# A change to a kernel

A Trainium2 kernel in raw Bass for eight cores. Each change is traced through the code before it is run; then its result is given, and at the end why.

## The inputs

From the reference program:

~~~python
kernel_name = 'mk_prb_d1_jaxref_2048_58958e'
def setup_inputs(seed: int = 0):
    np.random.seed(seed)
    _w = jnp.asarray
    def _L0_attn_setup():
        import jax, jax.numpy as jnp
        import numpy as np
        H = 64
        P = 64
        HID = 2048
        N = 128
        G_ = 1
        LC = 256
        K = 4
        INTER = 2 * HID
        CONV_DIM = INTER + 2 * G_ * N
        PROJ = INTER + CONV_DIM + H
        EPS = 1e-05
        def segment_sum(x):
            T = x.shape[-1]
            xe = jnp.broadcast_to(x[..., None], x.shape + (T,))
            mask_lo = jnp.tril(jnp.ones((T, T), dtype=bool), -1)
            xe = jnp.where(mask_lo, xe, 0.0)
            seg = jnp.cumsum(xe, axis=-2)
            mask = jnp.tril(jnp.ones((T, T), dtype=bool), 0)
            return jnp.where(mask, seg, -jnp.inf)
        key = jax.random.key(seed)
        ks = jax.random.split(key, 4)
        B, S = (4, 1024)
        return {'hidden_states': jax.random.normal(ks[0], (B, S, HID), jnp.float32), 'in_proj_w': jax.random.normal(ks[1], (HID, PROJ), jnp.float32) * 0.02, 'in_proj_b': jnp.zeros((PROJ,), jnp.float32), 'conv_w': jax.random.normal(ks[2], (CONV_DIM, K), jnp.float32) * 0.2, 'dt_bias': jnp.ones((H,), jnp.float32), 'A_log': jnp.log(jnp.arange(1, H + 1, dtype=jnp.float32)), 'D': jnp.ones((H,), jnp.float32), 'norm_weight': jnp.ones((INTER,), jnp.float32), 'out_proj_w': jax.random.normal(ks[3], (INTER, HID), jnp.float32) * 0.02, 'out_proj_b': jnp.zeros((HID,), jnp.float32)}
    _L0_attn_in = _L0_attn_setup()
    def _L0_ffn_setup():
        import jax, jax.numpy as jnp
        import numpy as np
        E, TOPK, H, I = (8, 2, 2048, 4096)
        SOFTCAP = 30.0
        key = jax.random.key(seed)
        ks = jax.random.split(key, 5)
        s = 1.0 / np.sqrt(H)
        si = 1.0 / np.sqrt(I)
        return {'hidden_states': jax.random.normal(ks[0], (4, 2048, H), jnp.float32), 'w_gate': jax.random.normal(ks[1], (H, E), jnp.float32) * s, 'w1': jax.random.normal(ks[2], (E, H, I), jnp.float32) * s, 'w3': jax.random.normal(ks[3], (E, H, I), jnp.float32) * s, 'w2': jax.random.normal(ks[4], (E, I, H), jnp.float32) * si}
    _L0_ffn_in = _L0_ffn_setup()
    _d = {
        "L0_attn_hidden_states": _L0_attn_in["hidden_states"],
        "L0_attn_in_proj_w": _L0_attn_in["in_proj_w"],
        "L0_attn_in_proj_b": _L0_attn_in["in_proj_b"],
        "L0_attn_conv_w": _L0_attn_in["conv_w"],
        "L0_attn_dt_bias": _L0_attn_in["dt_bias"],
        "L0_attn_A_log": _L0_attn_in["A_log"],
        "L0_attn_D": _L0_attn_in["D"],
        "L0_attn_norm_weight": _L0_attn_in["norm_weight"],
        "L0_attn_out_proj_w": _L0_attn_in["out_proj_w"],
        "L0_attn_out_proj_b": _L0_attn_in["out_proj_b"],
        "L0_ffn_w_gate": _L0_ffn_in["w_gate"],
        "L0_ffn_w1": _L0_ffn_in["w1"],
        "L0_ffn_w3": _L0_ffn_in["w3"],
        "L0_ffn_w2": _L0_ffn_in["w2"],
    }
    _x0 = _d["L0_attn_hidden_states"]
    _d["L0_attn_hidden_states"] = jax.random.normal(jax.random.fold_in(jax.random.key(seed), 1), (4, 2048, 2048), dtype=_x0.dtype)
    del _x0
    return _d
~~~

## The kernel

This version passes the check below. Parts that the changes do not touch are left out, as marked.

~~~python
import numpy as np
from collections import namedtuple
from contextlib import ExitStack
import concourse.bacc as bacc
import concourse.bass as bass
import concourse.mybir as mybir
from concourse.bass_utils import run_bass_kernel_spmd
F32 = mybir.dt.float32
BF16 = mybir.dt.bfloat16
I32 = mybir.dt.int32
ALU = mybir.AluOpType
AF = mybir.ActivationFunctionType
AX = mybir.AxisListType
D = 2048
TPC = 1024
# ... lines 16 to 20 left out
NK = 16
NFT = 32
EPS = 1e-5
# ... lines 24 to 34 stand in the diff
    for main in range(2):
        jobs.append(Job("dt", main, 0, 0, 0, None, None))
# ... lines 37 to 44 left out
        for ft in range(NFT):
            jobs.append(Job("hs", main, ft, u, 2, q, s))
            u, q, s = u + 2, q + 1, s + 1
    for ft in range(NFT):
        jobs.append(Job("gate", 1, ft, u, 2, None, s))
        u, s = u + 2, s + 1
    return jobs
# ... lines 52 to 57 stand in the diff
    def mark(self, inst):
        inst.then_inc(self.sem, 1)
# ... lines 60 to 65 left out
def build_nc():
# ... lines 67 to 69 left out
        return nc.dram_tensor(name, list(shape), F32, kind="ExternalInput").ap()
    def dint(name, shape, dtype):
        return nc.dram_tensor(name, list(shape), dtype, kind="Internal").ap()
# ... lines 73 to 75 left out
    wa_dt = din("wa_dt", (128, NK * 64))
# ... lines 77 to 104 left out
    hs_d = dint("hs_d", (NFT, 128, TPC), BF16)
    sg_d = dint("sg_d", (NFT, 128, TPC), BF16)
# ... lines 107 to 114 left out
    def sems(name, n):
        return [sem(f"{name}{i}") for i in range(n)]
    id128b = sbt("id128b", (128, 128), BF16)
    id128fs = sbt("id128fs", (128, 128))
# ... lines 119 to 124 left out
    rtc = sbt("rtc", (128, 112))
# ... lines 126 to 129 left out
    sb_bg = sbt("sb_bg", (128, NFT))
# ... lines 131 to 146 left out
    slotT = sbt("slotT", (128, NTILE, 4))
    tokI = sbt("tokI", (128, NTILE), I32)
    destI = sbt("destI", (128, 4 * NTILE), I32)
    gateS = sbt("gateS", (128, NTILE))
# ... lines 151 to 153 left out
    def sf(o, n, parts=128):
        return mem.ap()[0:parts, o:o + n]
    def sb(o, n, parts=128):
        return mem.ap().bitcast(BF16)[0:parts, 2 * o:2 * o + n]
# ... lines 158 to 169 left out
    rts = [sf(49152 + i * 64, 64) for i in range(16)]
    rmaskb = sb(50176, 64)
    whT = sf(25088, 512)
    bTh = sb(25600, TPC)
    hswh = [sb(26112 + i * 2048, 4096) for i in range(2)]
    xb = [sf(30208 + i * 1028, 1027) for i in range(2)]
# ... lines 176 to 198 stand in the diff
    sbf = [[sb(o + c * 256, 512) for c in range(8)] for o in (8192, 29696)]
    hsw = [sb(10240 + i * 256, 512) for i in range(4)]
    sst = [sf(11264 + i * 512, 512) for i in range(2)]
    stmp = sf(14336, 512)
    eax = [sf(14848 + i * 512, 512) for i in range(2)]
    hsT = [sb(24576 + i * 2048, 4096) for i in range(2)]
# ... lines 205 to 216 left out
    def psf(i, n=512, p=128):
        return psb[i].ap()[0:p, 0:n]
# ... lines 219 to 222 left out
    ln_ld, xn_st = sems("ln_ld", 3), sems("xn_st", 2)
    ln_va, ln_sq, ln_sc, ln_nrm, ln_tr, ln_ev3, ln_ev4 = (sem(n) for n in (
        "ln_va", "ln_sq", "ln_sc", "ln_nrm", "ln_tr", "ln_ev3", "ln_ev4"))
# ... lines 226 to 232 stand in the diff
        sem(n) for n in ("sc_ac", "sc_df", "sc_ex", "sc_w", "tm_tr", "tm_ev", "bt_tr", "bt_ev",
                         "ht_tr", "tw_ev", "u0_mm", "s0_ev"))
    ap_rdy, ap_ld, g_mm, g_ev, dc_mm, dc_ev = (sem(n) for n in (
        "ap_rdy", "ap_ld", "g_mm", "g_ev", "dc_mm", "dc_ev"))
    sv_st, sv_ld = sem("sv_st"), sem("sv_ld")
    hg_ld, sg_ld = sems("hg_ld", 2), sems("sg_ld", 2)
# ... lines 239 to 245 left out
    wo_ld, xr_ld, o_st = sems("wo_ld", 4), sems("xr_ld", 2), sems("o_st", 2)
    xz_rdy = sem("xz_rdy")
    fw_ld, xg_ld, sc_st = sems("fw_ld", RING), sems("xg_ld", 3), sems("sc_st", 2)
    ti_tr, ti_ev6, ti_ev7, fa_mm, fa_act, fa_ev, fb_mm, fb_ev, to_tr, to_ev = (
        sem(n) for n in ("ti_tr", "ti_ev6", "ti_ev7", "fa_mm", "fa_act", "fa_ev",
                         "fb_mm", "fb_ev", "to_tr", "to_ev"))
# ... lines 252 to 261 stand in the diff
        for dst, src in [
            (convw, conv_w_t), (sb_ba, ba_conv), (sb_badt, ba_dtc), (sb_bg, bg_t),
            (sb_dtb, dt_bias), (aneg, a_log), (sb_dexp, d_exp), (sb_nw, nw_t), (sb_hm, hmask),
            (id128fs, id128f), (id64fs, id64f), (rtc, rtc_in),
        ]:
            sp_.dma_start(out=dst, in_=src).then_inc(cs_ld, 16)
        for i in range(16):
            if i >= 3:
                sp_.wait_ge(ln_nrm, i - 2)
# ... lines 271 to 273 left out
            if i == 2:
                sp_.dma_start(out=tab_d, in_=tab_in).then_inc(tb_in, 16)
            if 2 <= i <= 9:
                sp_.wait_ge(ln_nrm, i - 1)
                sp_.dma_start(out=xn_d[(i - 2) * 128:(i - 1) * 128, :], in_=ln_bf[i % 2]
                              ).then_inc(xn_st[i % 2], 16)
        sp_.wait_ge(tb_sc, 256)
        with nc.allow_non_contiguous_dma(reason="16-byte records"):
            sp_.dma_start(out=slotT, in_=tab_d.rearrange("(t p) f -> p t f", p=128)
                          ).then_inc(tb_ld, 16)
        sp_.wait_ge(ap_rdy, 1)
        for i in range(3):
            for hh in range(2):
                sp_.dma_start(out=apart[hh][i * 32:(i + 1) * 32, :],
                              in_=a16[i][hh * 32:(hh + 1) * 32, :]).then_inc(ap_ld, 16)
# ... lines 289 to 295 stand in the diff
                sp_.wait_ge(bt_ev, 2)
# ... lines 297 to 315 stand in the diff
                sp_.wait_ge(xg_rdy, 8 * (g - 1))
            sp_.dma_start(out=hsg[g % 2].rearrange("p (f t) -> p f t", f=4),
                          in_=hs_d[4 * g:4 * g + 4, :, :].rearrange("f p t -> p f t")
                          ).then_inc(hg_ld[g % 2], 16)
            sp_.dma_start(out=sgg[g % 2].rearrange("p (f t) -> p f t", f=4),
                          in_=sg_d[4 * g:4 * g + 4, :, :].rearrange("f p t -> p f t")
                          ).then_inc(sg_ld[g % 2], 16)
        sp_.wait_ge(xg_rdy, 64)
        sp_.wait_ge(sc_st[0], 32 * NTILE)
        sp_.wait_ge(sc_st[1], 32 * NTILE)
        sp_.dma_start(out=bo_s, in_=bo_b).then_inc(bo_ld, 16)
        for n in range(34):
            if n >= 2:
                m = n - 2
                sp_.wait_ge(op_ev, m + 1)
# ... lines 331 to 333 left out
            if n < 32:
                rows, cols = (n % 8) * 128, slice((n // 8) * 512, (n // 8 + 1) * 512)
                for dst, src in ((xr, x_main[rows:rows + 128, cols]),
                                 (ya, y2_d[rows:rows + 128, cols]),
                                 (yb, y2_d[TPC + rows:TPC + rows + 128, cols])):
                    sp_.dma_start(out=dst[n % 2], in_=src).then_inc(xr_ld[n % 2], 16)
        sp_.wait_ge(o_st[0], 256)
        sp_.wait_ge(o_st[1], 256)
    def gpsimd_program(gp):
# ... lines 343 to 361 stand in the diff
                for j in range(16):
                    gp.indirect_dma_start(
# ... lines 364 to 376 stand in the diff
                if s < 32:
                    w_rows = (w1_rows, w3_rows)[d]
                    j = s
                else:
                    w_rows = w2_rows
                    j = (s - 32) * 2 + d
                gp.indirect_dma_start(
                    out=ring[n % RING][:, d * 2048:(d + 1) * 2048], out_offset=None,
                    in_=w_rows,
                    in_offset=bass.IndirectOffsetOnAxis(ap=widx[:, r * 32 + j:r * 32 + j + 1],
                                                        axis=0)).then_inc(fw_ld[n % RING], 16)
        def gather(r, t):
            n = TB0[r] + t
            if n >= 3:
                gp.wait_ge(ti_tr, 2 * (n - 2))
            gp.indirect_dma_start(
                out=xgs[n % 3], out_offset=None, in_=xn_d,
                in_offset=bass.IndirectOffsetOnAxis(ap=tokI[:, n:n + 1], axis=0),
                bounds_check=TPC - 1, oob_is_err=False).then_inc(xg_ld[n % 3], 16)
        def scatter(r, c):
            gp.wait_ge(to_ev, TO0[r] + 4 * (c + 1) * NTG[r])
            for t in range(NBT[r]):
                n = TB0[r] + t
                gp.indirect_dma_start(
# ... lines 401 to 441 stand in the diff
            n = 7 * g + c
            gp.wait_ge(hx_ev, 4 * g + c // 2 + 1)
            if n >= 4:
                gp.wait_ge(us_mm, n - 3)
            gp.tensor_tensor(hsw[n % 4].rearrange("p (h d) -> p h d", h=8),
# ... lines 447 to 450 left out
        def decay(g, c):
            n = 7 * g + c
            if n >= 1:
                gp.wait_ge(ss_rdy, n)
# ... lines 455 to 460 left out
        gp.wait_ge(sv_ld, 16)
# ... lines 462 to 465 left out
        for u in range(64):
# ... lines 467 to 476 left out
            gp.wait_ge(y1_rdy, u + 1)
            gp.wait_ge(yt_rdy, u + 1)
            gp.tensor_tensor(yt[u % 2], yt[u % 2], y1[u % 2], op=ALU.add).then_inc(ys_rdy, 1)
        gp.wait_ge(xg_rdy, 64)
        gp.wait_ge(ss_mm, 64)
        for dc in range(4):
            if dc >= 2:
                gp.wait_ge(op_mm, 8 * (dc - 1))
# ... lines 485 to 487 left out
    def tensor_program(pe):
# ... lines 489 to 515 left out
        pe.wait_ge(ln_ev3, 16)
        pe.wait_ge(ln_ev4, 16)
# ... lines 518 to 525 stand in the diff
                    pe.wait_ge(tm_ev, 1)
                for hf in range(2):
                    for k in range(NK):
                        m = pe.matmul(psf(6 + hf, 512, 64), w[:, k * 64:(k + 1) * 64],
                                      xs[k][:, hf * 512:(hf + 1) * 512],
                                      start=(k == 0), stop=(k == NK - 1))
                    m.then_inc(dt_mm, 1)
                return
# ... lines 534 to 543 stand in the diff
            pe.wait_ge(st_rdy, ft + 1)
            if ft >= 2:
# ... lines 546 to 550 left out
        def halo_state(g):
# ... lines 552 to 558 left out
            m.then_inc(u0_mm, 1)
# ... lines 560 to 570 left out
        for ft in range(2, NFT):
# ... lines 572 to 598 left out
                          bch[:, c * 128:(c + 1) * 128], cm[:, c * 128:(c + 1) * 128],
                          start=True, stop=True)
# ... lines 601 to 607 stand in the diff
        for r in range(8):
            for h in range(NPS[r]):
# ... lines 610 to 616 stand in the diff
        pe.wait_ge(tm_ev, 3)
# ... lines 618 to 625 stand in the diff
                for g in range(2):
                    if n >= 1:
                        pe.wait_ge((ti_ev6, ti_ev7)[g], n)
                    for j in range(8):
                        k = g * 8 + j
                        m = pe.transpose(psh(6 + g)[:, j * 128:(j + 1) * 128],
                                         xgs[n % 3][:, k * 128:(k + 1) * 128], id128b)
                    m.then_inc(ti_tr, 1)
        def rows_out(r, dt_i):
            pe.wait_ge(fb_ev, FB0[r] + (dt_i + 1) * NPS[r])
            for g in range(NTG[r]):
                n = TO0[r] + dt_i * NTG[r] + g
                if n >= 2:
# ... lines 639 to 681 stand in the diff
                                      start=(it == 0), stop=(it == NFT - 1))
# ... lines 683 to 688 stand in the diff
            if u >= 1:
                pe.wait_ge(er_act, 2 * u)
                pe.wait_ge(ea_act, u)
            h0 = 8 * g + 2 * j
            a_t = sk.apart[h0 // 32][:, hf * 512:(hf + 1) * 512]
# ... lines 694 to 722 left out
        def squares(u):
            hf = (u % 8) // 4
            pe.wait_ge(sq_rdy, u + 1)
            for c in range(4):
                m = pe.matmul(psf(7)[:, hf * 4 + c:hf * 4 + c + 1],
# ... lines 728 to 735 stand in the diff
            hs_rows(0, cc)
        for c in range(6):
            state_in(0, c)
        for u in range(64):
            g, k = u // 8, u % 8
            hf, j = k // 4, k % 4
# ... lines 742 to 750 left out
            pe.wait_ge(sb_rdy, 8 * g + hf * 4 + 4)
# ... lines 752 to 785 left out
    def scalar_program(ac):
# ... lines 787 to 789 left out
        for i in range(18):
            if i < 16:
                ls = lnst[:, (i % 2) * 4:(i % 2) * 4 + 4]
                ac.wait_ge(ln_va, i + 1)
                ac.activation(ls[:, 2:3], ls[:, 1:2], AF.Sqrt, bias=epsc).then_inc(ln_sq, 1)
            if 1 <= i <= 16:
# ... lines 796 to 802 left out
                ac.activation(ln_bf[t % 2], ln_x[t % 3], AF.Identity, scale=ls[:, 2:3],
                              bias=ls[:, 3:4]).then_inc(ln_nrm, 1)
# ... lines 805 to 817 left out
        def softplus(main):
            ac.wait_ge(dt_mm, 2 * main + 2)
# ... lines 820 to 825 left out
            ac.activation(dtv, dtv, AF.Ln, bias=1.0).then_inc(dt_ln, 1)
        def evict(job):
            ct, b = job.ft, job.q % 2
            if job.q >= 2:
                old = CONVS[job.q - 2]
                ac.wait_ge(cv_rdy, job.q - 1)
                if old.kind == "hs":
                    ac.wait_ge(st_rdy, old.s + 1)
# ... lines 834 to 840 stand in the diff
                ac.activation(acc[b][:, hf * 512:(hf + 1) * 512], ps, AF.Identity,
                              bias=w3ba[:, ct:ct + 1], scale=convw[:, ct * 4 + 3:ct * 4 + 4]
                              ).then_inc(pj_ev, 1)
        def stage_free(s):
            if s >= 3 + NFT:
                ac.wait_ge(st_sp[s % 3], 16 * spills(s - 3))
            elif s >= 3:
                ac.wait_ge(ht_tr, s - 2)
        def silu(job):
            ac.wait_ge(cv_rdy, job.q + 1)
            if job.kind == "hs":
                stage_free(job.s)
                ac.activation(st[job.s % 3], acc[job.q % 2], AF.Silu).then_inc(st_rdy, 1)
            elif job.kind == "B":
                if job.main:
                    ac.wait_ge(bt_tr, 1)
                ac.activation(bch, acc[job.q % 2], AF.Silu).then_inc(bc_rdy, 1)
            else:
                ac.activation(cm, acc[job.q % 2], AF.Silu).then_inc(bc_rdy, 1)
        def halo_state(g):
            ac.wait_ge(u0_mm, g + 1)
# ... lines 862 to 866 left out
        ac.wait_ge(pj_mm, JOBS[2].u0 + 1)
        ac.wait_ge(cs_dv, 2)
        ac.activation(prev3[:, 99:102], psf(JOBS[2].u0 % 3)[:, 61:64], AF.Identity, scale=sb_hm,
                      bias=bah).then_inc(pj_ev, 1)
        ac.wait_ge(sc_df, 1)
        ac.activation(wex, tmpd, AF.Exp).then_inc(sc_ex, 1)
        for ft in range(NFT):
            evict(JOBS[3 + ft])
            silu(JOBS[3 + ft - 1] if ft else JOBS[1])
            if ft == 1:
                ac.wait_ge(bt_tr, 1)
                ac.activation(bTh, psh(3), AF.Identity).then_inc(bt_ev, 1)
# ... lines 879 to 883 left out
        evict(JOBS[37])
        halo_state(7)
        silu(JOBS[36])
        ac.wait_ge(sc_df, 2)
        ac.activation(dtv, dtp, AF.Ln)
# ... lines 889 to 939 stand in the diff
            for hh in range(2):
                ac.wait_ge(sa_mm, 3 * u + hh + 1)
                if u >= 2:
                    ac.wait_ge(mt_rdy, 2 * (u - 2) + hh + 1)
                for c4 in range(4):
                    q = (hf * 4 + c4) * 64 + h0 + hh
                    e = ac.activation(eb[u % 2][hh][:, c4 * 128:(c4 + 1) * 128],
                                      psf(hh)[:, c4 * 128:(c4 + 1) * 128], AF.Exp,
                                      bias=sk.ebT[:, q:q + 1])
# ... lines 949 to 957 left out
        def state_copy(g, c):
# ... lines 959 to 963 left out
            if g == 1 and c == 0:
                ac.wait_ge(sc_st[0], 32 * NTILE)
            ac.activation(sbf[g % 2][c], s_in, AF.Identity).then_inc(sb_rdy, 1)
        def square(u):
            g, hf, j = u // 8, (u % 8) // 4, u % 4
# ... lines 969 to 993 left out
        ac.activation(rstd, psf(7, 8), AF.Sqrt, bias=epsc, scale=1.0 / INTER).then_inc(rs_act, 1)
    def vector_program(ve):
# ... lines 996 to 1002 left out
        ve.tensor_tensor(sb_badt, sb_badt, sb_dtb, op=ALU.add)
# ... lines 1004 to 1018 left out
        def router_choice():
# ... lines 1020 to 1031 left out
            ve.tensor_tensor(rmaskb, oh1, oh2, op=ALU.add).then_inc(rt_mask, 1)
# ... lines 1033 to 1131 left out
        def conv(job):
            b, ct = job.q % 2, job.ft
            ve.wait_ge(pj_ev, job.u0 + 2)
            pv = prev3[:, ct * 3:ct * 3 + 3]
            if job.main:
                own.step(ve.tensor_copy(xb[b][:, 0:3], pv))
            else:
                own.mark(ve.tensor_scalar(pv, xb[b][:, 1024:1027], sb_hm, None, op0=ALU.mult))
            for k in range(3):
                c = ve.scalar_tensor_tensor(acc[b], xb[b][:, k:k + 1024],
                                            convw[:, ct * 4 + k:ct * 4 + k + 1], acc[b],
                                            op0=ALU.mult, op1=ALU.add)
                if k < 2:
                    own.step(c)
            c.then_inc(cv_rdy, 1)
        def halo_rows(ft):
            g = ft // 4
            ve.wait_ge(ht_tr, ft + 1)
            if g >= 2 and ft % 4 == 0:
                ve.wait_ge(u0_mm, g - 1)
# ... lines 1152 to 1158 left out
        own.step(ve.tensor_scalar(tmpd, dtp, aneg, None, op0=ALU.mult))
# ... lines 1160 to 1165 left out
        ve.tensor_tensor(wex, wex, dtp, op=ALU.mult).then_inc(sc_w, 1)
# ... lines 1167 to 1171 left out
        for ft in range(2, NFT):
# ... lines 1173 to 1177 left out
        own.mark(ve.tensor_scalar(tmpd, dtp, aneg, None, op0=ALU.mult))
        own.step(ve.memset(wex, 1.0))
        own.step(ve.memset(ones_c[:, :, 0], 0.0))
        own.step(ve.tensor_tensor_scan(acum, wex, tmpd, 0.0, op0=ALU.mult, op1=ALU.add))
# ... lines 1182 to 1185 left out
        conv(JOBS[36])
        halo_rows(31)
        own.step(ve.tensor_copy(a16[0], acum))
        own.step(ve.tensor_tensor(tmp2, acum, a16[0], op=ALU.subtract))
        own.step(ve.tensor_copy(a16[1], tmp2))
# ... lines 1191 to 1196 stand in the diff
        own.mark(ve.tensor_tensor(wex, wex, dtp, op=ALU.mult))
        own.settle()
# ... lines 1199 to 1202 left out
        conv(JOBS[38])
        conv(JOBS[39])
        ve.wait_ge(tm_tr, 2)
        ve.tensor_copy(ebT, psf(6)).then_inc(tm_ev, 1)
        ve.tensor_copy(wT, psf(7)).then_inc(tm_ev, 1)
# ... lines 1208 to 1242 stand in the diff
                ve.wait_ge(to_tr, n + 1)
                ve.tensor_tensor(
                    rows[:, t0:t1_, (dt_i % 4) * 128:(dt_i % 4 + 1) * 128],
                    psf(6 + n % 2, (t1_ - t0) * 128).rearrange("p (t d) -> p t d", d=128),
# ... lines 1247 to 1266 stand in the diff
            ve.wait_ge(dk_rdy, n + 1)
            if 8 * g + c >= 1:
                ve.wait_ge(sb_rdy, 8 * g + c)
            ve.tensor_tensor(sst[(c + 1) % 2], stmp, psf(6), op=ALU.add).then_inc(ss_rdy, 1)
        def gate(u):
            g, hf, j = u // 8, (u % 8) // 4, u % 4
# ... lines 1273 to 1280 left out
        ve.wait_ge(sc_st[0], 32 * NTILE)
        ve.wait_ge(sc_st[1], 32 * NTILE)
        for c in range(6):
            state_sum(0, c)
        for u in range(64):
            g, k = u // 8, u % 8
            hf, j = k // 4, k % 4
# ... lines 1288 to 1303 left out
            ve.scalar_tensor_tensor(y1[u % 2], hsg[g % 2][:, j * 1024 + hf * 512:][:, 0:512],
                                    sb_dexp[:, 4 * g + j:4 * g + j + 1], psf(3),
                                    op0=ALU.mult, op1=ALU.add).then_inc(y1_rdy, 1)
# ... lines 1307 to 1310 left out
        for n in range(32):
# ... lines 1312 to 1321 left out
            ve.tensor_tensor(ob[n % 2], ob[n % 2], yb[n % 2], op=ALU.add).then_inc(op_ev, 1)
# ... lines 1323 to 1330 left out
def _prep_static(inputs):
# ... lines 1332 to 1369 left out
    d["id64f"] = np.eye(64, dtype=f)
    d["sel_in"] = W(np.concatenate([np.eye(32, dtype=f)] * 3 + [np.zeros((32, 32), f)], axis=0))
    d["mask_in"] = W(np.where(np.arange(128)[None, :] >= np.arange(128)[:, None], 0.0, -1.0e30)
                     .astype(f))
    d["tri_in"] = np.triu(np.ones((128, 128), f), 1)
# ... lines 1375 to 1381 stand in the diff
    rtc[:, 48:56] = rtc[:, 40:48]
    rtc[:, 56:64] = rtc[:, 40:48] + TPC
    rtc[:, 64:96] = np.arange(32)[None, :] * 128 + np.arange(128)[:, None]
    d["rtc_in"] = rtc
    tab = np.zeros((NTILE, 128, 4), f)
# ... lines 1387 to 1408 left out
~~~

## The check

Each version is built for the chip and then run in the instruction-level simulator with its race detector on. The run must end, and the outputs must be finite and agree with the reference within bounds. A version can fail by a data race, a semaphore race, a deadlock, NaN or inf, wrong values, a read of memory that it has not written, or a refusal by the build. The simulator fills memory that was never written with NaN and refuses most reads of bytes that still belong to an earlier tile. The race detector takes semaphore waits and drains, with what follows from them, as order. Queue order serves between TensorE's matmuls and transposes, except in the row-tile case below; on another engine it does not order a compute instruction's write after an earlier compute instruction's read, whatever the distance. It also counts as data races, when nothing orders them, two engines on one PSUM bank and 32-partition quadrant, reads included; two matmuls from different row tiles of one tiling mode into one bank and quadrant; and two Pool instructions in which different Q7 cores both read or both write the same 16 partitions, the cores being counted from each operand's start partition. A wait on an engine's compute instruction covers its earlier compute instructions. Most reads of SBUF or PSUM bytes last written under another tensor's name are refused, padding included.

## Change 1, to the kernel above

~~~diff
--- before.py
+++ after.py
@@ -24,11 +24,17 @@
 NBT = [8, 8, 6, 4, 4, 3, 3, 2]
 NSP = 3
 HBT = [4, 4, 3]
-TB0 = [sum(NBT[:r]) for r in range(9)]
-NTILE = TB0[8]
+NTILE = sum(NBT)
+ORDER = [3, 4, 5, 6, 0, 1, 2, 7]
+NSMALL = 4
 EW = [128 * (HBT[r] if r < NSP else NBT[r]) for r in range(8)]
 NPS = [2 if r < NSP else 1 for r in range(8)]
 RING = 6
+def before(r, count):
+    return sum(count[q] for q in ORDER[:ORDER.index(r)])
+def small(r):
+    return ORDER.index(r) < NSMALL
+TB0 = [before(r, NBT) for r in range(8)]
 Job = namedtuple("Job", "kind main ft u0 nu q s")
 def projection_jobs():
     jobs, u, q, s = [], 0, 0, 0
@@ -52,6 +58,9 @@
 JOBS = projection_jobs()
 CONVS = [job for job in JOBS if job.q is not None]
 WR = 6
+N2, NPRE = 38, 44
+SLOT_OF = {n: (n - NPRE + 1) * 176 // (len(JOBS) - NPRE) - 1 for n in range(NPRE, len(JOBS))}
+JOB_AT = {slot: n for n, slot in SLOT_OF.items()}
 class Own:
     def __init__(self, eng, sem):
         self.eng, self.sem, self.n = eng, sem, 0
@@ -176,23 +185,35 @@
     acc = [sf(32264 + i * 1024, 1024) for i in range(2)]
     st = [sb(34312 + i * 512, TPC) for i in range(3)]
     wring = [sb(35848 + i * 1024, 2048) for i in range(WR)]
+    def w_buf(n):
+        return wring[n % WR] if n < N2 else wring[(n - N2) % 2]
     bch = sb(41992, TPC)
     dtp, dtv, acum, wex, tmpd = (sf(42504 + i * 1024, 1024, 64) for i in range(5))
     tmp2 = sf(47624, 1024, 64)
     a16 = [sb(48648 + i * 512, TPC, 64) for i in range(3)]
-    xg_t = sb(0, 16384)
-    hT_t = sb(8192, 32768)
-    yTb = [sf(24576 + i * 1024, 1024) for i in range(2)]
+    yT_large = [sf(24576 + i * 1024, 1024) for i in range(2)]
+    yT_small = [sf(20480 + i * 512, 512) for i in range(2)]
     xgs = [sb(26624 + i * 1024, 2048) for i in range(3)]
-    rowsb = [sf(29696 + i * 4096, 4096) for i in range(2)]
-    s1b = [sb(37888 + i * 256, 512) for i in range(2)]
-    ring = [sb(38400 + (i + 2) % RING * 2048, 4096) for i in range(RING)]
+    rows_large = [sf(29696 + i * 4096, 4096) for i in range(2)]
+    rows_small = [sf(21504 + i * 2048, 2048) for i in range(2)]
+    s1_large = [sb(37888 + i * 256, 512) for i in range(2)]
+    s1_small = [sb(25600 + i * 256, 512) for i in range(2)]
+    ring = [sb(38400 + i * 2048, 4096) for i in range(RING)]
+    def xg_half(r, b):
+        w = EW[r] * NPS[r]
+        return sb((8192 if small(r) else 0) + b * 4 * w, 8 * w)
     def xg(r, k):
         w = EW[r] * NPS[r]
-        return xg_t[:, k * w:(k + 1) * w]
+        return sb((8192 if small(r) else 0) + k * w // 2, w)
     def h_tile(r, it):
         w = EW[r] * NPS[r]
-        return hT_t[:, it * w:(it + 1) * w]
+        return sb((12288 if small(r) else 8192) + it * w // 2, w)
+    def yTb(r, b):
+        return (yT_small if small(r) else yT_large)[b]
+    def rowsb(r, b):
+        return (rows_small if small(r) else rows_large)[b]
+    def s1b(r, b):
+        return (s1_small if small(r) else s1_large)[b]
     eb = [[sf((i * 2 + j) * 512, 512) for j in range(2)] for i in range(2)]
     hsg = [sb(2048, 4096), sb(12288, 4096)]
     sgg = [sb(4096, 4096), sb(6144, 4096)]
@@ -226,7 +247,7 @@
     rt_mm, rt_th, rt_mx, rt_ex, rt_mask, rt_cnt, rt_rec = (sem(n) for n in (
         "rt_mm", "rt_th", "rt_mx", "rt_ex", "rt_mask", "rt_cnt", "rt_rec"))
     tb_sc, tb_ld, tb_idx = (sem(n) for n in ("tb_sc", "tb_ld", "tb_idx"))
-    wr_ld, st_sp = sems("wr_ld", WR), sems("st_sp", 3)
+    wr_ld, wr2_ld, st_sp = sems("wr_ld", WR), sems("wr2_ld", 2), sems("st_sp", 3)
     dt_mm, dt_ln, dt_rdy, pj_mm, pj_ev, cv_rdy, bc_rdy, st_rdy = (sem(n) for n in (
         "dt_mm", "dt_ln", "dt_rdy", "pj_mm", "pj_ev", "cv_rdy", "bc_rdy", "st_rdy"))
     sc_ac, sc_df, sc_ex, sc_w, tm_tr, tm_ev, bt_tr, bt_ev, ht_tr, tw_ev, u0_mm, s0_ev = (
@@ -252,10 +273,20 @@
     dv_own, ac_own, gp_own = sem("dv_own"), sem("ac_own"), sem("gp_own")
     NCS = 12
     NTG = [(NBT[r] + 3) // 4 for r in range(8)]
-    TO0 = [16 * sum(NTG[:r]) for r in range(9)]
-    FP0 = [32 * sum(NPS[:r]) for r in range(9)]
-    FB0 = [16 * sum(NPS[:r]) for r in range(9)]
+    TO0 = [16 * before(r, NTG) for r in range(8)]
+    FP0 = [32 * before(r, NPS) for r in range(8)]
+    FB0 = [16 * before(r, NPS) for r in range(8)]
+    TO_ALL, FB_ALL = 16 * sum(NTG), 16 * sum(NPS)
     NU = JOBS[-1].u0 + 2
+    U2 = JOBS[N2].u0
+    def pj_bank(u):
+        return u % 3 if u < U2 else u % 2
+    def pairs(r):
+        return 2 if small(r) else 3
+    def pair_bank(r, q):
+        return 2 + 2 * (q % 2) if small(r) else 2 * (q % 3)
+    def down_bank(r, q):
+        return 2 + q % 4 if small(r) else q % 6
     def spills(s):
         return len([i for i in range(NFT, s + 1) if i % 3 == s % 3])
     def sync_program(sp_):
@@ -289,7 +320,14 @@
         for job in JOBS:
             if job.s is None or not job.main:
                 continue
-            if job.kind == "gate" and job.ft == 0:
+            if job.kind == "hs":
+                sp_.wait_ge(st_rdy, job.s + 1)
+                dst = hs_d[job.ft, :, :]
+            else:
+                sp_.wait_ge(pj_ev, job.u0 + 2)
+                dst = sg_d[job.ft, :, :]
+            sp_.dma_start(out=dst, in_=st[job.s % 3]).then_inc(st_sp[job.s % 3], 16)
+            if job.kind == "hs" and job.ft == 1:
                 sp_.wait_ge(s0_ev, 8)
                 sp_.wait_ge(ap_ld, 96)
                 sp_.wait_ge(tm_ev, 3)
@@ -297,19 +335,12 @@
                 sp_.wait_ge(g_ev, 2)
                 sp_.wait_ge(dc_ev, 1)
                 sp_.dma_start(out=sv_d, in_=kept_p).then_inc(sv_st, 16)
-            if job.kind == "hs":
-                sp_.wait_ge(st_rdy, job.s + 1)
-                dst = hs_d[job.ft, :, :]
-            else:
-                sp_.wait_ge(pj_ev, job.u0 + 2)
-                dst = sg_d[job.ft, :, :]
-            sp_.dma_start(out=dst, in_=st[job.s % 3]).then_inc(st_sp[job.s % 3], 16)
         sp_.wait_ge(sv_st, 16)
         for b in range(3):
             sp_.wait_ge(st_sp[b], 16 * spills(93 + b))
         sp_.wait_ge(fb_mm, FB0[7])
-        sp_.wait_ge(ti_ev6, TB0[8])
-        sp_.wait_ge(ti_ev7, TB0[8])
+        sp_.wait_ge(ti_ev6, NTILE)
+        sp_.wait_ge(ti_ev7, NTILE)
         sp_.dma_start(out=kept_s, in_=sv_d).then_inc(sv_ld, 16)
         for g in range(8):
             if g >= 2:
@@ -343,19 +374,22 @@
         for dst, src in [(id128b, id128f), (sb_wg, wg_t), (trib, tri_in), (selb, sel_in),
                          (maskb, mask_in)]:
             gp.dma_start(out=dst, in_=src).then_inc(cg_ld, 16)
-        for n, job in enumerate(JOBS):
+        def job_weights(n):
+            job = JOBS[n]
             if n >= WR:
-                old = JOBS[n - WR]
+                old = JOBS[n - (WR if n < N2 else 2)]
                 if old.kind == "dt":
                     gp.wait_ge(dt_mm, 2 * old.main + 2)
                 else:
                     gp.wait_ge(pj_mm, old.u0 + old.nu)
+            ld = wr_ld[n % WR] if n < N2 else wr2_ld[(n - N2) % 2]
             if job.kind == "dt":
-                gp.dma_start(out=wring[n % WR][:, 0:1024], in_=wa_dt).then_inc(wr_ld[n % WR], 16)
+                gp.dma_start(out=w_buf(n)[:, 0:1024], in_=wa_dt).then_inc(ld, 16)
             else:
                 w_hbm = wb_t if job.kind == "gate" else wa_t
-                gp.dma_start(out=wring[n % WR], in_=w_hbm[job.ft, :, :]
-                             ).then_inc(wr_ld[n % WR], 16)
+                gp.dma_start(out=w_buf(n), in_=w_hbm[job.ft, :, :]).then_inc(ld, 16)
+        for n in range(N2 + 2):
+            job_weights(n)
             if n == WR - 1:
                 gp.wait_ge(tb_in, 16)
                 gp.wait_ge(rt_rec, 1)
@@ -364,13 +398,13 @@
                         out=tab_d, out_offset=bass.IndirectOffsetOnAxis(ap=sidx[:, j:j + 1], axis=0),
                         in_=rec[:, j, :], in_offset=None).then_inc(tb_sc, 16)
         def ring_free(n):
-            r, s = n // 48, n % 48
+            r, s = ORDER[n // 48], n % 48
             if s < 32:
                 gp.wait_ge(fa_mm, FP0[r] + (s + 1) * NPS[r])
             else:
                 gp.wait_ge(fb_mm, FB0[r] + (s - 31) * NPS[r])
         def expert_weights(n):
-            r, s = n // 48, n % 48
+            r, s = ORDER[n // 48], n % 48
             if n >= RING:
                 ring_free(n - RING)
             for d in range(2):
@@ -401,41 +435,49 @@
                     out=y2_quart,
                     out_offset=bass.IndirectOffsetOnAxis(ap=destI[:, c * NTILE + n:c * NTILE + n + 1],
                                                          axis=0),
-                    in_=rowsb[c % 2][:, t * 512:(t + 1) * 512], in_offset=None,
+                    in_=rowsb(r, c % 2)[:, t * 512:(t + 1) * 512], in_offset=None,
                     bounds_check=8 * TPC - 1, oob_is_err=False).then_inc(sc_st[c % 2], 16)
-        gp.wait_ge(dc_ev, 1)
-        gp.wait_ge(ap_ld, 96)
-        for n in range(4):
-            expert_weights(n)
+        gp.wait_ge(dt_mm, 4)
+        expert_weights(0)
         gp.wait_ge(xn_st[0], 64)
         gp.wait_ge(xn_st[1], 64)
         gp.wait_ge(tb_idx, 1)
         gp.wait_ge(xz_rdy, 1)
         for t in range(3):
-            gather(0, t)
-        gp.wait_ge(pj_mm, NU)
-        for n in range(4, RING):
-            expert_weights(n)
-        for t in range(3, NBT[0]):
-            gather(0, t)
-        for r in range(8):
+            gather(ORDER[0], t)
+        job_weights(40)
+        job_weights(41)
+        gp.wait_ge(dc_ev, 1)
+        gp.wait_ge(ap_ld, 96)
+        expert_weights(1)
+        job_weights(42)
+        expert_weights(2)
+        expert_weights(3)
+        job_weights(43)
+        expert_weights(4)
+        expert_weights(5)
+        for t in range(3, NBT[ORDER[0]]):
+            gather(ORDER[0], t)
+        for i, r in enumerate(ORDER):
             for s in range(48):
-                if r > 0 or s >= RING:
-                    expert_weights(r * 48 + s)
-                if r < 7 and s == 24:
-                    for t in range(min(3, NBT[r + 1])):
-                        gather(r + 1, t)
-                if r < 7 and s == 37:
-                    for t in range(3, NBT[r + 1]):
-                        gather(r + 1, t)
+                if i > 0 or s >= RING:
+                    expert_weights(i * 48 + s)
+                if i < 7 and s == 24:
+                    for t in range(min(3, NBT[ORDER[i + 1]])):
+                        gather(ORDER[i + 1], t)
+                if i < 7 and s == 37:
+                    for t in range(3, NBT[ORDER[i + 1]]):
+                        gather(ORDER[i + 1], t)
+                if i * 48 + s + 1 in JOB_AT:
+                    job_weights(JOB_AT[i * 48 + s + 1])
                 if s == 43:
                     scatter(r, 0)
                 if s == 47:
                     scatter(r, 1)
-                if r >= 1 and s == 3:
-                    scatter(r - 1, 2)
-                if r >= 1 and s == 7:
-                    scatter(r - 1, 3)
+                if i >= 1 and s == 2:
+                    scatter(ORDER[i - 1], 2)
+                if i >= 1 and s == 5:
+                    scatter(ORDER[i - 1], 3)
         scatter(7, 2)
         scatter(7, 3)
         def weigh(g, c):
@@ -518,8 +560,11 @@
         def project(n):
             job = JOBS[n]
             xs = x0 if job.main else x1
-            w = wring[n % WR]
-            pe.wait_ge(wr_ld[n % WR], 16 * (n // WR + 1))
+            w = w_buf(n)
+            if n < N2:
+                pe.wait_ge(wr_ld[n % WR], 16 * (n // WR + 1))
+            else:
+                pe.wait_ge(wr2_ld[(n - N2) % 2], 16 * ((n - N2) // 2 + 1))
             if job.kind == "dt":
                 if job.main:
                     pe.wait_ge(dt_rdy, 1)
@@ -534,10 +579,12 @@
             for hf in range(job.nu):
                 u = job.u0 + hf
                 t0, nt = (hf * 512, 512) if job.nu == 2 else (960, 64)
-                if u >= 3:
+                if u >= U2:
+                    pe.wait_ge(pj_ev, max(U2, u - 1))
+                elif u >= 3:
                     pe.wait_ge(pj_ev, u - 2)
                 for k in range(NK):
-                    m = pe.matmul(psf(u % 3, nt), w[:, k * 128:(k + 1) * 128],
+                    m = pe.matmul(psf(pj_bank(u), nt), w[:, k * 128:(k + 1) * 128],
                                   xs[k][:, t0:t0 + nt], start=(k == 0), stop=(k == NK - 1))
                 m.then_inc(pj_mm, 1)
         def halo_rows(ft):
@@ -601,7 +648,7 @@
         m.then_inc(g_mm, 1)
         pe.wait_ge(tm_ev, 3)
         pe.matmul(psf(6), onesf, dtv[:, 0:512], start=True, stop=True).then_inc(dc_mm, 1)
-        for n in range(41, len(JOBS)):
+        for n in range(41, NPRE):
             project(n)
         nreg = [[pe.shape_register(2 * r + h) for h in range(NPS[r])] for r in range(8)]
         one = pe.to_reg(1)
@@ -610,7 +657,6 @@
                 count = pe.value_load(cntI[0:1, 2 * r + h:2 * r + h + 1], min_val=1,
                                       max_val=EW[r])
                 pe.move_shape([nreg[r][h]], [[(one, count), (one, one), (one, one), (one, one)]])
-        pe.wait_ge(pj_ev, NU)
         pe.wait_ge(s0_ev, 8)
         pe.wait_ge(bt_ev, 2)
         pe.wait_ge(tw_ev, 32)
@@ -618,8 +664,9 @@
         pe.wait_ge(g_ev, 2)
         pe.wait_ge(dc_ev, 1)
         def rows_in(r):
-            if r >= 1:
-                pe.wait_ge(to_ev, TO0[r - 1])
+            i = ORDER.index(r)
+            if i >= 1:
+                pe.wait_ge(to_ev, TO0[ORDER[i - 1]])
             for t in range(NBT[r]):
                 n = TB0[r] + t
                 pe.wait_ge(xg_ld[n % 3], 16 * (n // 3 + 1))
@@ -639,43 +686,49 @@
                     pe.wait_ge(to_ev, n - 1)
                 for t in range(g * 4, min(g * 4 + 4, NBT[r])):
                     m = pe.transpose(psf(6 + n % 2)[:, (t % 4) * 128:(t % 4 + 1) * 128],
-                                     yTb[dt_i % 2][:, t * 128:(t + 1) * 128], id128fs)
+                                     yTb(r, dt_i % 2)[:, t * 128:(t + 1) * 128], id128fs)
                 m.then_inc(to_tr, 1)
-        rows_in(0)
-        for r in range(8):
+        rows_in(ORDER[0])
+        for i, r in enumerate(ORDER):
             w = EW[r]
-            pe.wait_ge(ti_ev6, TB0[r + 1])
-            pe.wait_ge(ti_ev7, TB0[r + 1])
+            pe.wait_ge(ti_ev6, TB0[r] + NBT[r])
+            pe.wait_ge(ti_ev7, TB0[r] + NBT[r])
             pe.wait_ge(fb_ev, FB0[r])
+            if i == NSMALL:
+                pe.wait_ge(pj_ev, NU)
             for it in range(NFT):
-                n = r * 48 + it
+                n = i * 48 + it
                 pe.wait_ge(fw_ld[n % RING], 32 * (n // RING + 1))
                 for h in range(NPS[r]):
                     q = FP0[r] + it * NPS[r] + h
-                    if q >= 3:
-                        pe.wait_ge(fa_ev, q - 2)
+                    if q >= pairs(r):
+                        pe.wait_ge(fa_ev, q - pairs(r) + 1)
                     for d in range(2):
                         for k in range(NK):
                             m = pe.matmul(
-                                psf(2 * (q % 3) + d, w).shape_from_register(nreg[r][h]),
+                                psf(pair_bank(r, q) + d, w).shape_from_register(nreg[r][h]),
                                 ring[n % RING][:, d * 2048 + k * 128:][:, 0:128],
                                 xg(r, k)[:, h * w:(h + 1) * w].shape_from_register(nreg[r][h]),
                                 start=(k == 0), stop=(k == NK - 1))
                     m.then_inc(fa_mm, 1)
-            if r < 7:
-                rows_in(r + 1)
-            pe.wait_ge(fa_ev, FP0[r + 1])
-            pe.wait_ge(ti_ev6, TB0[min(r + 2, 8)])
-            pe.wait_ge(ti_ev7, TB0[min(r + 2, 8)])
+                if n in JOB_AT:
+                    project(JOB_AT[n])
+            if i < 7:
+                rows_in(ORDER[i + 1])
+            pe.wait_ge(fa_ev, FP0[r] + 32 * NPS[r])
+            n_in = TB0[r] + NBT[r] + (NBT[ORDER[i + 1]] if i < 7 else 0)
+            pe.wait_ge(ti_ev6, n_in)
+            pe.wait_ge(ti_ev7, n_in)
             for dt_i in range(16):
-                n = r * 48 + 32 + dt_i
+                n = i * 48 + 32 + dt_i
                 pe.wait_ge(fw_ld[n % RING], 32 * (n // RING + 1))
                 for h in range(NPS[r]):
                     q = FB0[r] + dt_i * NPS[r] + h
-                    if q >= 6:
-                        pe.wait_ge(fb_ev, q - 5)
+                    nb = 2 * pairs(r)
+                    if q >= nb:
+                        pe.wait_ge(fb_ev, q - nb + 1)
                     for it in range(NFT):
-                        m = pe.matmul(psf(q % 6, w).shape_from_register(nreg[r][h]),
+                        m = pe.matmul(psf(down_bank(r, q), w).shape_from_register(nreg[r][h]),
                                       ring[n % RING][:, it * 128:(it + 1) * 128],
                                       h_tile(r, it)[:, h * w:(h + 1) * w].shape_from_register(
                                           nreg[r][h]),
@@ -683,6 +736,8 @@
                     m.then_inc(fb_mm, 1)
                 if dt_i >= 1:
                     rows_out(r, dt_i - 1)
+                if n in JOB_AT:
+                    project(JOB_AT[n])
             rows_out(r, 15)
         def spread(u):
             g, hf, j = u // 8, (u % 8) // 4, u % 4
@@ -728,8 +783,8 @@
                               sq[u % 2][:, c * 128:(c + 1) * 128], onesb[:, 0:1],
                               start=(u == 0 and c == 0), stop=(u == 63 and c == 3))
             m.then_inc(ss_mm, 1)
-        pe.wait_ge(fb_ev, FB0[8])
-        pe.wait_ge(to_ev, TO0[8])
+        pe.wait_ge(fb_ev, FB_ALL)
+        pe.wait_ge(to_ev, TO_ALL)
         pe.wait_ge(sv_ld, 16)
         spread(0)
         for cc in range(4):
@@ -834,7 +889,7 @@
                 else:
                     ac.wait_ge(bc_rdy, {36: 2, 37: 3}.get(JOBS.index(old), 1))
             for hf in range(2):
-                ps = psf((job.u0 + hf) % 3)
+                ps = psf(pj_bank(job.u0 + hf))
                 ac.wait_ge(pj_mm, job.u0 + hf + 1)
                 ac.activation(xb[b][:, 3 + hf * 512:3 + (hf + 1) * 512], ps, AF.Identity,
                               bias=sb_ba[:, ct:ct + 1])
@@ -889,51 +944,62 @@
         ac.activation(wex, tmpd, AF.Exp)
         ac.activation(decv, acum.rearrange("p (c l) -> p c l", c=8)[:, :, 127], AF.Exp
                       ).then_inc(sc_ex, 1)
-        for ft in range(NFT):
-            evict(JOBS[38 + ft])
-            silu(JOBS[38 + ft - 1])
-            if ft == 2:
+        def main_tile(n):
+            job = JOBS[n]
+            if job.kind == "hs":
+                evict(job)
+                silu(JOBS[n - 1])
+                return
+            stage_free(job.s)
+            for hf in range(2):
+                ac.wait_ge(pj_mm, job.u0 + hf + 1)
+                ac.activation(st[job.s % 3][:, hf * 512:(hf + 1) * 512],
+                              psf(pj_bank(job.u0 + hf)), AF.Silu,
+                              bias=sb_bg[:, job.ft:job.ft + 1]).then_inc(pj_ev, 1)
+            if job.ft == 0:
+                silu(JOBS[n - 1])
+        for n in range(N2, NPRE):
+            main_tile(n)
+            if n == 40:
                 ac.wait_ge(bt_tr, 2)
                 ac.activation(bT, psh(3), AF.Identity).then_inc(bt_ev, 1)
                 ac.wait_ge(g_mm, 1)
                 for i in range(2):
                     ac.activation(gt[:, i * 512:(i + 1) * 512], psf(4 + i), AF.Identity
                                   ).then_inc(g_ev, 1)
-        for ft in range(NFT):
-            job = JOBS[70 + ft]
-            stage_free(job.s)
-            for hf in range(2):
-                ac.wait_ge(pj_mm, job.u0 + hf + 1)
-                ac.activation(st[job.s % 3][:, hf * 512:(hf + 1) * 512], psf((job.u0 + hf) % 3),
-                              AF.Silu, bias=sb_bg[:, ft:ft + 1]).then_inc(pj_ev, 1)
-            if ft == 0:
-                silu(JOBS[69])
         def rows_in(r):
             for t in range(NBT[r]):
                 n = TB0[r] + t
                 ac.wait_ge(ti_tr, 2 * n + 1)
-                ac.activation(xg_t[:, 0:8 * EW[r] * NPS[r]].rearrange("p (k c) -> p k c", k=8)
+                ac.activation(xg_half(r, 0).rearrange("p (k c) -> p k c", k=8)
                               [:, :, t * 128:(t + 1) * 128],
                               psh(6).rearrange("p (k c) -> p k c", k=8), AF.Identity
                               ).then_inc(ti_ev6, 1)
-        ac.wait_ge(sv_st, 16)
-        rows_in(0)
-        for r in range(8):
+        rows_in(ORDER[0])
+        for i, r in enumerate(ORDER):
             w = EW[r]
-            for i in range(32 * NPS[r]):
-                q = FP0[r] + i
-                ac.wait_ge(fa_mm, q + 1)
-                if q >= 2:
-                    ac.wait_ge(fa_ev, q - 1)
-                ac.activation(s1b[q % 2][:, 0:w], psf(2 * (q % 3), w), AF.Silu).then_inc(fa_act, 1)
-            if r < 7:
-                rows_in(r + 1)
+            for it in range(NFT):
+                for h in range(NPS[r]):
+                    q = FP0[r] + it * NPS[r] + h
+                    ac.wait_ge(fa_mm, q + 1)
+                    if q >= 2:
+                        ac.wait_ge(fa_ev, q - 1)
+                    ac.activation(s1b(r, q % 2)[:, 0:w], psf(pair_bank(r, q), w), AF.Silu
+                                  ).then_inc(fa_act, 1)
+                if i * 48 + it in JOB_AT:
+                    main_tile(JOB_AT[i * 48 + it])
+            if i < 7:
+                rows_in(ORDER[i + 1])
+            if i == 0:
+                ac.wait_ge(sv_st, 16)
             for dt_i in range(16):
                 for h in range(NPS[r]):
                     q = FB0[r] + dt_i * NPS[r] + h
                     ac.wait_ge(fb_mm, q + 1)
-                    ac.activation(yTb[dt_i % 2][:, h * w:(h + 1) * w], psf(q % 6, w), AF.Identity
-                                  ).then_inc(fb_ev, 1)
+                    ac.activation(yTb(r, dt_i % 2)[:, h * w:(h + 1) * w], psf(down_bank(r, q), w),
+                                  AF.Identity).then_inc(fb_ev, 1)
+                if i * 48 + 32 + dt_i in JOB_AT:
+                    main_tile(JOB_AT[i * 48 + 32 + dt_i])
         def decays(u):
             g, hf, j = u // 8, (u % 8) // 4, u % 4
             h0 = 8 * g + 2 * j
@@ -1191,6 +1257,17 @@
         own.step(ve.tensor_tensor(tmp2, tmp2, a16[1], op=ALU.subtract))
         ve.tensor_copy(a16[2], tmp2).then_inc(ap_rdy, 1)
         conv(JOBS[37])
+        ve.wait_ge(tb_ld, 16)
+        ve.tensor_copy(tokI, slotT[:, :, 0])
+        ve.tensor_copy(gateS, slotT[:, :, 2])
+        for c in range(4):
+            m = ve.tensor_scalar(destI[:, c * NTILE:(c + 1) * NTILE], slotT[:, :, 1], 4.0,
+                                 float(c), op0=ALU.mult, op1=ALU.add)
+        m.then_inc(tb_idx, 1)
+        ve.wait_ge(u0_mm, 8)
+        for i in range(3):
+            z = ve.memset(xgs[i], 0.0)
+        z.then_inc(xz_rdy, 1)
         ve.wait_ge(sc_ex, 2)
         own.step(ve.tensor_scalar(dtv, dtv, -200.0, None, op0=ALU.max))
         own.step(ve.tensor_tensor(tmpd, dtv, acum, op=ALU.subtract))
@@ -1208,35 +1285,24 @@
         conv(JOBS[40])
         ve.wait_ge(dc_mm, 1)
         ve.tensor_copy(decB, psf(6)).then_inc(dc_ev, 1)
-        ve.wait_ge(tb_ld, 16)
-        ve.tensor_copy(tokI, slotT[:, :, 0])
-        ve.tensor_copy(gateS, slotT[:, :, 2])
-        for c in range(4):
-            m = ve.tensor_scalar(destI[:, c * NTILE:(c + 1) * NTILE], slotT[:, :, 1], 4.0,
-                                 float(c), op0=ALU.mult, op1=ALU.add)
-        m.then_inc(tb_idx, 1)
-        ve.wait_ge(u0_mm, 8)
-        for i in range(3):
-            z = ve.memset(xgs[i], 0.0)
-        z.then_inc(xz_rdy, 1)
-        for ft in range(3, NFT):
-            conv(JOBS[38 + ft])
+        for n in range(41, NPRE):
+            conv(JOBS[n])
         def rows_in(r):
             for t in range(NBT[r]):
                 n = TB0[r] + t
                 ve.wait_ge(ti_tr, 2 * n + 2)
-                ve.tensor_copy(xg_t[:, 8 * EW[r] * NPS[r]:16 * EW[r] * NPS[r]].rearrange("p (k c) -> p k c", k=8)
+                ve.tensor_copy(xg_half(r, 1).rearrange("p (k c) -> p k c", k=8)
                                [:, :, t * 128:(t + 1) * 128],
                                psh(7).rearrange("p (k c) -> p k c", k=8)).then_inc(ti_ev7, 1)
         def rows_out(r, dt_i):
             c = dt_i // 4
             if dt_i % 4 == 0:
-                if r == 0 and c == 0:
+                if r == ORDER[NSMALL] and c == 0:
                     for b in range(3):
                         ve.wait_ge(st_sp[b], 16 * spills(93 + b))
-                if c >= 2 or r >= 1:
+                if c >= 2 or r != ORDER[0]:
                     ve.wait_ge(sc_st[c % 2], 32 * TB0[r] + (16 * NBT[r] if c >= 2 else 0))
-            rows = rowsb[c % 2].rearrange("p (t d) -> p t d", d=512)
+            rows = rowsb(r, c % 2).rearrange("p (t d) -> p t d", d=512)
             for g in range(NTG[r]):
                 n = TO0[r] + dt_i * NTG[r] + g
                 t0, t1_ = g * 4, min(g * 4 + 4, NBT[r])
@@ -1247,20 +1313,33 @@
                     gateS[:, TB0[r] + t0:TB0[r] + t1_].unsqueeze(2).to_broadcast(
                         [128, t1_ - t0, 128]),
                     op=ALU.mult).then_inc(to_ev, 1)
-        ve.wait_ge(sv_st, 16)
-        rows_in(0)
-        for r in range(8):
+        rows_in(ORDER[0])
+        for i, r in enumerate(ORDER):
             w = EW[r]
+            if i == NSMALL:
+                ve.wait_ge(sc_st[0], 32 * TB0[r])
+                ve.wait_ge(sc_st[1], 32 * TB0[r])
             for it in range(NFT):
+                if i == 0 and it == 16:
+                    ve.wait_ge(sv_st, 16)
                 for h in range(NPS[r]):
                     q = FP0[r] + it * NPS[r] + h
                     ve.wait_ge(fa_act, q + 1)
-                    ve.tensor_tensor(h_tile(r, it)[:, h * w:(h + 1) * w], psf(2 * (q % 3) + 1, w),
-                                     s1b[q % 2][:, 0:w], op=ALU.mult).then_inc(fa_ev, 1)
-            if r < 7:
-                rows_in(r + 1)
+                    ve.tensor_tensor(h_tile(r, it)[:, h * w:(h + 1) * w],
+                                     psf(pair_bank(r, q) + 1, w), s1b(r, q % 2)[:, 0:w],
+                                     op=ALU.mult).then_inc(fa_ev, 1)
+                n = JOB_AT.get(i * 48 + it)
+                if n is not None and JOBS[n].kind == "hs":
+                    conv(JOBS[n])
+            if i < 7:
+                rows_in(ORDER[i + 1])
             for dt_i in range(16):
-                rows_out(r, dt_i)
+                if dt_i >= 1:
+                    rows_out(r, dt_i - 1)
+                n = JOB_AT.get(i * 48 + 32 + dt_i)
+                if n is not None and JOBS[n].kind == "hs":
+                    conv(JOBS[n])
+            rows_out(r, 15)
         def state_sum(g, c):
             n = 7 * g + c
             ve.wait_ge(us_mm, n + 1)
@@ -1375,7 +1454,7 @@
     rtc = np.zeros((128, 112), f)
     rtc[:, 0:8] = np.arange(8)
     rtc[:, 8:16] = 7 - np.arange(8)
-    rtc[:, 16:24] = 128 * np.array(TB0[:8])
+    rtc[:, 16:24] = 128 * np.array(TB0)
     rtc[:, 24:24 + NSP] = 128 * np.array(HBT)
     rtc[:, 32:32 + NSP] = 1.0
     rtc[:, 40:48] = np.arange(8)[None, :] * 128 + np.arange(128)[:, None]
~~~

### Trace

1. The hunks in order.
   - Region order `ORDER=[3,4,5,6,0,1,2,7]`; `TB0` is cumulative in that order.
   - `SLOT_OF/JOB_AT` put jobs 44 and up into expert slots.
   - `w_buf`: two weight buffers from job 38.
   - Small and large SBUF maps for xg, h, yT, rows and s1; `ring` is no longer rotated.
   - New `wr2_ld`; `TO0/FP0/FB0` reordered; `pj_bank`, `pair_bank`, `down_bank`.
   - SP: the `sv_d` save moves to just after the spill of hs ft 1.
   - Pool: split weight prefetch, scatters at s 2 and 5.
   - PE, ACT and DVE: projections interleaved, waits on `sv_st` and `NU` moved, index and memset block moved earlier, `rows_out` one step later.
   - `rtc` takes the new `TB0`.

2. Counts. JOBS: 0-2 halo dt/B/C, 3-34 halo hs, 35 dt, 36 B, 37 C, 38-69 hs, 70-101 gate, so 102. u0 is 0 for JOBS[1], 2 for JOBS[2] (one unit), 3 for JOBS[3], 67 for 36, 69 for 37, 71 for 38. Thus U2=71 and NU=199. Slots: n=44 gives 176//58-1=2, n=45 gives 5, n=101 gives 175 = 3*48+31. No two jobs share a slot, and the last sits on the last up slot of the fourth region.

3. Do the projection banks collide at the switch from three to two? u=71 uses bank 1 and waits `pj_ev >= 71`, so every earlier unit is evicted. u=72 uses bank 0, also 71. u=73 waits 72, and u=71 on bank 1 is out. In general u waits u-1, which counts unit u-2. Closed.

4. Expert banks. Small pairs use banks 2/3 and 4/5; q waits `fa_ev >= q-1`, so q-2 on the same pair is out. Downs use 2+q%4 and wait `fb_ev >= q-3`. Up to down: `fa_ev >= FP0[r]+32*NPS[r]`. Down to up: `fb_ev >= FB0[r]`. Banks 2-5 before the first expert: u=68 was evicted by the wait of 71, and `bt_ev`, `g_ev`, `s0_ev` are still waited. Region 4 takes banks 0/1 only after `pj_ev >= NU`. Its first q=128 uses banks 4/5, free by the same waits. Banks 6/7 keep `tm_ev`, `dc_ev`, `ti_ev*` and `to_ev`.

5. Weight buffers. Job 38 takes wring[0], last held by 36; 39 takes wring[1], last held by 37. `old = JOBS[n-2]` waits its `pj_mm`. PE waits `wr2_ld` 16*((n-38)//2+1): 16 for 38, 32 for 40, 32 loads each at 101. A load starts only after PE consumed the previous one, so no partial completions mix on one semaphore.

6. Does the ring overwrite live bytes? ring[0] is 38400-40448, over wring[2..4], last jobs 32-34. `gp.wait_ge(dt_mm, 4)` is met by JOBS[35] on PE, which covers earlier PE instructions. ring[1] is 40448-42496, over wring[5] and bch (41992-42504). It waits `dc_ev`, whose `dc_mm` follows the bch matmuls. ring[2..5] cover dtp to a16. `dc_ev` follows the DVE users, `sc_ex` brings the ACT ones, and `ap_ld >= 96` the a16 readers.

7. Is `widx` ready for `expert_weights(0)`, which no longer waits `dc_ev`? Its writer is left out; the router part of the DVE program precedes conv. PE's main dt project waits `dt_rdy` or `tm_ev`, the latter a DVE increment, and then gives `dt_mm` 4, so DVE's earlier work is covered.

8. The small map, in words: xg 8192-12288, h 12288-20480, yT 20480-21504, rows 21504-25600, s1 25600-26112, xgs 26624-29696. None reaches acc (32264), st (34312) or wring[0..1] (35848-37896). s1 lies over bTh, and ACT has passed `u0_mm 8` in `halo_state(7)`. xgs lies over hswh, and the memset waits `u0_mm 8`. Positions of x0, x1 and kept_p are left out. The code treats 0-8192 as live main input and 16384 and up as kept: DVE waits `sv_st` at it 16, where h_tile is 12288+16*256=16384, and ACT before its first yT. That fits x1 being dead between them.

9. Large map entry. xg at 0-8192 is written by `rows_in(ORDER[4])`, while x0 feeds projections. ACT has waited `pj_mm` 199 in main_tile(101); DVE waits `ti_tr`, issued by PE after that projection. h 8192-24576 covers rows_small: DVE waits both `sc_st` at i==4. yT_large 24576-26624 overlaps the second small row buffer to 25600: ACT reaches it through region-4 `fa_ev`, which DVE increments after those waits. rows_large overlaps xb, acc, st and wring; DVE waits all `st_sp` at `r == ORDER[NSMALL]`.

10. Deadlock in the pre-phase? Pool issues jobs 0-39, then waits `xz_rdy`, which DVE gives after conv(37), needing only project(37), `tb_ld` and `u0_mm`. Then 40 and 41; then `dc_ev`, needing project(40). SP blocks after spilling s=33. ACT's pre-loop reaches silu(42), s=36, needing the spill of s=33, already issued. silu(43), s=37, needs s=34, behind the SP block, whose waits (`g_ev`, `dc_ev`, `bt_ev`) are met by then.
    PE project(38) now needs `pj_ev` 71, which is evict(37). Its printed waits are an older conv and project(37). The PE lines around it are left out.

11. Deadlock in the slots? Pool at s=1 issues job 44, waiting for 42, which is in the pre-phase. Later jobs wait for one about six slots back, whose weights were sent. scatter(r,0) at s=43 needs rows_out 3, done by PE at slot 36. DVE's rows_out 8 waits that scatter; Pool reaches 43 with ring slot 37 consumed, and DVE is then only near rows_out 4. scatter(prev,3) at s=5 precedes any region work DVE would withhold: region 4's `sc_st` waits need only s=5, whose ring slot is the previous region's last down.

12. Interleaved convs. At a hs slot ACT evicts n, then silu(n-1), whose conv ran in DVE's previous slot; DVE's conv(n) waits `pj_ev`. Gate job 70 runs silu(69) after its own eviction, with stage s=64 waiting only for spill 61. No cycle.

13. Order-dependent totals. `to_ev`, `fa_mm`, `fb_mm`, `ti_ev`, `sc_st` all use prefixes in ORDER. Region 4 has TB0=14, so `sc_st` is 448 = 2*16*14. The last region is still 7, so `scatter(7,…)` and `FB0[7]` remain right. `widx` and `cntI` are indexed by r, ring by position i. `rtc[:,16:24]` hands the record bases the new order; the code that consumes it is left out.

14. Stale PSUM columns beyond a register count: banks 2-5 were written in full before (bank 3 by eight bf16 transposes, 2 KiB). Extra h columns are not read by the down matmuls, whose shape uses the same register.

15. Weighing. No step found a fault. The riskiest access is xg of region 4 over x0, closed by the last projection at slot 175 before `rows_in` on PE, with `pj_mm` and `ti_tr` waited. What remains is the left-out layout of kept_p and prev3. The forecast is a pass.

Verdict before the run: it passes the check (chance of passing: 77 in 100).

### Result

The version passed the check. It also gave the right result on a Trainium2 chip.

## Why change 1 passed

A near version deadlocked:

~~~text
DeadlockException: Deadlock detected!
simulate(): machine quiescent with 18 timeline(s) still parked — deadlock:
  core 0 I-157: parked on SemWait { wait: SyncWait { sync_type: semaphore, id: 146, ant_name: Some("st_rdy"), wait_mode: sem_ge_imm, wait_value: Some(48), wait_reg: None }, receive_overhead_ns: 0 }
  core 0 I-16138: parked on SemWait { wait: SyncWait { sync_type: semaphore, id: 211, ant_name: Some("xg_ld1"), wait_mode: sem_ge_imm, wait_value: Some(48), wait_reg: None }, receive_overhead_ns: 12 }
[cut]
~~~

From that version to this one:

~~~diff
--- before.py
+++ after.py
@@ -463,6 +463,4 @@
                 if i > 0 or s >= RING:
                     expert_weights(i * 48 + s)
-                if i * 48 + s + 1 in JOB_AT:
-                    job_weights(JOB_AT[i * 48 + s + 1])
                 if i < 7 and s == 24:
                     for t in range(min(3, NBT[ORDER[i + 1]])):
@@ -471,4 +469,6 @@
                     for t in range(3, NBT[ORDER[i + 1]]):
                         gather(ORDER[i + 1], t)
+                if i * 48 + s + 1 in JOB_AT:
+                    job_weights(JOB_AT[i * 48 + s + 1])
                 if s == 43:
                     scatter(r, 0)
~~~

Pool runs its program in order, so a wait inside `job_weights` also holds back every gather printed after it. The tight place is `s == 37` of the first region.

`SLOT_OF[56]` is 13*176//58-1 = 38, so its weights are requested at s = 37. `old` is JOBS[54], whose slot is 11*176//58-1 = 32, the first down slot. PE reaches that projection only after `rows_in(ORDER[1])`, which needs all four gathers of region 4. The fourth, tile 7, is issued at s = 37.

In the near version `job_weights(JOB_AT[...])` stood above the gathers: Pool waited for `pj_mm` of job 54, and PE waited for tile 7. The message fits. `xg_ld1` >= 48 is 16*(7//3+1) with 7%3 = 1, exactly tile 7. `st_rdy` 48 is the spill of s = 47, job 53, whose `silu` runs inside `main_tile(54)`. The Pool timeline is not among the printed ones, but its park follows from the code: with PE at tile 7, every Pool wait before `job_weights(56)` is met, and so would be the `ti_tr` 10 of the gather behind it.

Here the gathers come first. `gather(4, 3)` waits only `ti_tr` 10, which tile 4's transposes give. The collision falls in this region alone: later down-slot dependences are requested at s = 38 (slots 87 and 135). The rule and Pool's park come from the code; tile 7 and the missing `silu` of job 53 come from the message.

The trace in hindsight. The forecast was right, but the trace did not test the point on which it turns. Step 11 came nearest: "Later jobs wait for one about six slots back, whose weights were sent". That is true of 56 and 54, slots 38 and 32, but PE must also pass `rows_in(ORDER[1])`, and the step never placed the gathers against `job_weights`.

One false step, 7: "waits `dt_rdy` or `tm_ev`"; the main branch waits for both, which only strengthens the order. Two ranges are also inexact: in step 6 ring[1] covers the end of wring[4] too (40448-40968), whose last job, 34, the `dt_mm` wait covers, and in step 9 h reaches only to 24576, so it covers rows_small in part.

Step 15 named the xg buffer as riskiest, not this queue order. Steps 7, 8, 10 and 13 rested on left-out lines; step 11's "only near rows_out 4" is a guess. The pass settles the doubts about kept_p and prev3 for the simulator, and the stated chip result for that run.

To carry over. When weight loads for interleaved work join an in-order issuing queue, trace each load's wait to the consumer's program position, and check that everything the consumer needs to get there is issued above that wait, especially where a slot crosses a phase boundary.
